# A change to a kernel

A Trainium2 kernel in raw Bass. Each change is traced through the code before it is run; then its result is given, and at the end why.

## The inputs

From the reference program:

~~~python
kernel_name = 'mk_seq_postln_d1_jaxref_r8_2f5ba0'
~~~

The reference program's inputs, by name, type and shape:

~~~text
L0_attn_hidden_states: float32 [2, 512, 512]
L0_attn_in_proj_w: float32 [18560, 512]
L0_attn_conv_w: float32 [10240, 1, 4]
L0_attn_conv_b: float32 [10240]
L0_attn_dt_bias: float32 [128]
L0_attn_A_log: float32 [128]
L0_attn_D: float32 [128]
L0_attn_norm_w: float32 [8192]
L0_attn_out_proj_w: float32 [512, 8192]
L0_ffn_w1: float32 [1376, 512]
L0_ffn_w3: float32 [1376, 512]
L0_ffn_w2: float32 [512, 1376]
L0_ffn_lora_A1: float32 [16, 512]
L0_ffn_lora_B1: float32 [1376, 16]
L0_ffn_lora_A3: float32 [16, 512]
L0_ffn_lora_B3: float32 [1376, 16]
L0_ffn_lora_A2: float32 [16, 1376]
L0_ffn_lora_B2: float32 [512, 16]
~~~

## The kernel

This version passes the check below. Parts that the changes do not touch are left out, as marked.

~~~python
import math
from contextlib import ExitStack
import concourse.bass as bass
from concourse import mybir
F32 = mybir.dt.float32
F32R = mybir.dt.float32r
ALU = mybir.AluOpType
ACT = mybir.ActivationFunctionType
AX = mybir.AxisListType
ds = bass.ds
P = 128
HID = 512
KH = HID // P
BATCH, LEN = 2, 512
TOK = BATCH * LEN
HEADS, HD, GROUPS = 128, 64, 8
DIN = HEADS * HD
TILES = DIN // P
TPG = TILES // GROUPS
# ... lines 20 to 25 left out
EPS = 1e-5
R = 16
FF = 1376
FT = FF // P
# ... lines 30 to 35 stand in the diff
    if c >= 2:
# ... lines 37 to 43 stand in the diff
        def sem(name):
            return ctx.enter_context(nc.semaphore(name))
        acum_scr = nc.dram_tensor("acum_scr", [HEADS, TOK], F32).ap()
        hT_hi = sb("hT_hi", [P, KH, TOK], F32R)
        hT_lo = sb("hT_lo", [P, KH, TOK], F32R)
        acc = sb("acc", [P, CH, HID])
# ... lines 50 to 56 left out
        wx_raw = sb("wx_raw", [P, KH, P])
        wz_raw = sb("wz_raw", [P, KH, P])
        wx_hi = sb("wx_hi", [P, KH, P], F32R)
# ... lines 60 to 70 left out
        CT = sb("CT", [P, TOK], stack=mix)
        B_tok = sb("B_tok", [P, BATCH, NST, P], stack=mix)
        G = sb("G", [P, CH, P], stack=mix)
        L = sb("L", [P, HPT, CH, P], stack=mix)
        xs = sb("xs", [P, CH, P], stack=mix)
        xsd = sb("xsd", [P, BATCH, NST, P], stack=mix)
        S = sb("S", [P, BATCH, NST, P], stack=mix)
# ... lines 78 to 83 left out
        wo_hi = sb("wo_hi", [P, TPG, HID], F32R, stack=mix)
        wo_lo = sb("wo_lo", [P, TPG, HID], F32R, stack=mix)
# ... lines 86 to 89 left out
        ysum = sb("ysum", [P, 2, P], stack=mix)
        convx = sb("convx", [P, PAIRS, TAPS + 1], stack=mix)
        convc = sb("convc", [P, GROUPS, TAPS + 1], stack=mix)
        D_sb = sb("D_sb", [P, TILES], stack=mix)
# ... lines 94 to 105 stand in the diff
        w2_lo = sb("w2_lo", [P, FA, HID], F32R)
        g_hi = sb("g_hi", [P, 2, FA, P], F32R)
        g_lo = sb("g_lo", [P, 2, FA, P], F32R)
        fin = sb("fin", [P, 2, HID])
        res = sb("res", [P, 2, HID])
        px = ctx.enter_context(nc.psum_tensor("px", [P, BATCH, LEN], F32))
        pz = ctx.enter_context(nc.psum_tensor("pz", [P, BATCH, LEN], F32))
        pd = ctx.enter_context(nc.psum_tensor("pd", [P, CH, P], F32))
# ... lines 114 to 122 stand in the diff
        s_par = sem("params_loaded")
        s_wdt = sem("wdt_loaded")
        s_wx = sem("wx_loaded")
        s_wz = sem("wz_loaded")
# ... lines 127 to 139 left out
        pe_t = sem("pe_x_turned")
# ... lines 141 to 150 left out
        wo_hi_ok = sem("wo_hi_ready")
# ... lines 152 to 157 left out
        th_z = sem("tanh_z_ready")
        l_relu = sem("L_exponent_ready")
        l_ok = sem("L_ready")
        dec_ok = sem("chunk_decay_ready")
        wst_ok = sem("state_decay_ready")
        e2_ok = sem("e2_ready")
        y_skip = sem("y_skip_written")
        yhi_ok = sem("y_hi_ready")
        yhi_early = sem("y_hi_chunk_0_but_last_tile")
        ysq_ok = sem("y_squared")
# ... lines 168 to 181 left out
        gl_ok = sem("L_times_G_ready")
        y_diag = sem("y_diag_written")
        e2_off = sem("carried_part_ready")
        ylo_ok = sem("y_lo_ready")
        ylo_early = sem("y_lo_chunk_0_but_last_tile")
        ysum_ok = sem("squares_of_tiles_summed")
        ms_ok = sem("mean_square_ready")
        acc_ok = sem("accumulated")
        c_half = sem("constants_set")
        wx_lo_ok = sem("wx_lo_ready")
        wz_lo_ok = sem("wz_lo_ready")
        wo_lo_ok = sem("wo_lo_ready")
        xsd_ok = sem("xsd_ready")
        acol_ok = sem("a_col_ready")
        wexp_ok = sem("state_decay_exponent_ready")
        y_add = sem("y_summed")
        y_ok = sem("y_gated")
        e2_free = sem("e2_free")
        rstd_ok = sem("rstd_ready")
        m_par = sem("mlp_lora_loaded")
        m_w1 = sem("mlp_w1_loaded")
        m_w3 = sem("mlp_w3_loaded")
        m_w2 = sem("mlp_w2_loaded")
        ln_st = sem("ln_stats")
        ln_mv = sem("ln_mean_var")
        ln_ve = sem("ln_var_eps")
        ln_r = sem("ln_rstd")
        ln_ok = sem("ln_done")
# ... lines 210 to 217 stand in the diff
        m_m2 = sem("mlp_w2_merged")
        m_hi1 = sem("mlp_w1_hi")
        m_hi3 = sem("mlp_w3_hi")
        m_hi2 = sem("mlp_w2_hi")
        m_lo1 = sem("mlp_w1_lo")
        m_lo3 = sem("mlp_w3_lo")
        m_lo2 = sem("mlp_w2_lo")
        m_h1 = sem("mlp_h1_product")
        m_h3 = sem("mlp_h3_product")
        m_th = sem("mlp_tanh")
# ... lines 228 to 230 left out
        m_ghi = sem("mlp_g_hi")
        m_glo = sem("mlp_g_lo")
        m_o = sem("mlp_out_product")
        m_r = sem("mlp_residual")
        def x_decayed(e, n):
            e.wait_ge(xs_ok, done(n + 1))
            e.wait_ge(wst_ok, done(n + 1))
# ... lines 238 to 243 left out
            i.then_inc(xsd_ok, 1)
# ... lines 245 to 249 left out
        def _(e):
# ... lines 251 to 284 left out
            def load_e2(n):
                e.wait_ge(e2_free, done(n))
# ... lines 287 to 290 left out
            def load_wo(n):
                e.wait_ge(wo_hi_ok, done(n))
                e.wait_ge(wo_lo_ok, done(n))
                e.dma_start(wo_raw[:, :], wo_d[ds(n, 1), :, :].rearrange("a p n -> (a p) n")).then_inc(s_wo, 16)
# ... lines 295 to 309 left out
            with e.Fori(0, GROUPS - 1) as g:
                group(g, False)
            group(GROUPS - 1, True)
# ... lines 313 to 322 stand in the diff
                else:
# ... lines 324 to 330 stand in the diff
                else:
# ... lines 332 to 338 stand in the diff
                else:
# ... lines 340 to 346 stand in the diff
            load_ff(FT, slice(FT * P, FF), FR)
            for c in range(CH):
                e.wait_ge(ln_ok, done(CH + c + 1))
                e.dma_start(out_d[c * P:(c + 1) * P, :], fin[:, c % 2, :]).then_inc(s_out[c % 2], 16)
            for s in s_out:
                e.wait_ge(s, 16 * CH // 2)
# ... lines 353 to 359 stand in the diff
                for b, k in steps:
                    t = slice(b * LEN, (b + 1) * LEN)
                    if before:
                        before(b, k)
                    e.matmul(ps[0:rows, b, :], w_hi[:, k, 0:rows], hT_hi[:, k, t], start=(k == 0), stop=False)
                    e.matmul(ps[0:rows, b, :], w_hi[:, k, 0:rows], hT_lo[:, k, t], start=False, stop=False)
                    mm = e.matmul(ps[0:rows, b, :], w_lo[:, k, 0:rows], hT_hi[:, k, t], start=False,
                                  stop=(k == KH - 1))
                return mm
            def project_x(m):
                e.wait_ge(wx_hi_ok, done(m + 1))
                e.wait_ge(wx_lo_ok, done(m + 1))
                e.wait_ge(taps, done(3 * m))
                project(px, wx_hi, wx_lo).then_inc(pe_x, 1)
            def project_z(m, n_z, n_c):
                e.wait_ge(wz_hi_ok, done(m + 1))
                e.wait_ge(wz_lo_ok, done(m + 1))
# ... lines 377 to 379 left out
            def project_z_end():
                project(pz, wz_hi, wz_lo, steps=STEPS[-1:]).then_inc(pe_z, 1)
# ... lines 382 to 398 left out
            for c in range(CH):
                mm = e.matmul(pd[:, c, :], xs[:, c, :], triu, start=True, stop=True)
            mm.then_inc(pe_cum, 1)
            e.wait_ge(dt_cp, done(2))
            for c in range(CH):
                mm = e.matmul(pw[:, c, :], triu, xs[:, c, :], start=True, stop=True)
            mm.then_inc(pe_cum, 1)
            def turn(n):
                for c in range(CH):
                    mm = e.transpose(pw[:, c, :], xT[:, c * P:(c + 1) * P], ident)
                mm.then_inc(pe_t, 1)
            def states(n):
                e.wait_ge(xsd_ok, done(n + 1))
                e.wait_ge(xs_ok, done(n + 1))
                for b in range(BATCH):
                    for c in range(NST):
                        mm = e.matmul(pw_st[:, b, c, :], B_tok[:, b, c, :], xsd[:, b, c, :],
                                      start=True, stop=True)
                mm.then_inc(pe_st, 1)
            def diag(n):
                e.wait_ge(gl_ok, done(HPT * (n + 1)))
                e.wait_ge(xs_ok, done(n + 1))
                e.wait_ge(y_diag, done(n))
                for c in range(CH):
                    for h in range(HPT):
                        mm = e.matmul(pd[h * HD:(h + 1) * HD, c, :], xs[:, c, h * HD:(h + 1) * HD], L[:, h, c, :],
                                      start=True, stop=True)
                mm.then_inc(pe_diag, 1)
            def off(n):
                e.wait_ge(rec, done(5 * (n + 1)))
                for b in range(BATCH):
                    for c in range(NST):
                        t = (b * CPB + c + 1) * P
                        mm = e.matmul(pw_st[:, b, c, :], S[:, b, c, :], CT[:, t:t + P], start=True, stop=True)
                mm.then_inc(pe_off, 1)
            def out_chunk(g, q, c, r):
                e.wait_ge(acc_ok, done(q - 1) if c >= 1 else done(q))
                if c == 0:
                    e.wait_ge(yhi_early, done(g + 1))
                    e.wait_ge(ylo_early, done(g + 1))
                for k in range(TPG):
                    if k == (TPG - 1 if c == 0 else 0):
                        e.wait_ge(yhi_ok, done(q + 1))
                        e.wait_ge(ylo_ok, done(q + 1))
                    e.matmul(po[:, r, :], y_hi[:, r, k, :], wo_hi[:, k, :], start=(k == 0), stop=False)
                    e.matmul(po[:, r, :], y_hi[:, r, k, :], wo_lo[:, k, :], start=False, stop=False)
                    mm = e.matmul(po[:, r, :], y_lo[:, r, k, :], wo_hi[:, k, :], start=False, stop=(k == TPG - 1))
                mm.then_inc(pe_out, 1)
            def squares(q, r):
                e.wait_ge(ysum_ok, done(q + 1))
# ... lines 449 to 470 stand in the diff
                e.wait_ge(m_m3, done(1))
                e.wait_ge(m_m2, done(1))
                for k in ks:
                    mm = e.transpose(turned[k][:, c, :], acc[:, c, k * P:(k + 1) * P], ident)
                mm.then_inc(m_t, 1)
            def group(g, last):
                m0, n0 = g * (TPG + 1), g * TPG
                e.wait_ge(x_ok, done(m0 + 1))
                e.wait_ge(ms_ok, done(g * CH))
                e.wait_ge(e2_off, done(n0))
                e.wait_ge(dt_cp, done(4))
                for c in range(CH):
                    mm = e.transpose(pw[:, c, :], xT[:, c * P:(c + 1) * P], ident)
                mm.then_inc(pe_tb, 1)
# ... lines 485 to 488 left out
                for c in range(CH):
                    mm = e.matmul(pw[:, c, :], xT[:, c * P:(c + 1) * P], CT[:, c * P:(c + 1) * P], start=True, stop=True)
                mm.then_inc(pe_g, 1)
                def wait_turn(k):
                    e.wait_ge(x_ok, done(m0 + k + 2))
                    e.wait_ge(g_ok, done(g + 1))
                    e.wait_ge(e2_off, done(n0 + k))
# ... lines 496 to 511 left out
                    project_z(m0 + TPG + 1, n0 + TPG, g + 1)
                states(n)
                if not last:
                    project_z_end()
# ... lines 516 to 527 stand in the diff
                e.wait_ge(wo_lo_ok, done(n + 1))
                e.wait_ge(e2_off, done(n + 1))
                e.wait_ge(y_diag, done(n + 1))
                for c in range(CH):
                    q = g * CH + c
                    out_chunk(g, q, c, c % 2)
                    if c % 2 == 0:
                        e.wait_ge(ms_ok, done(q))
# ... lines 536 to 544 left out
            e.wait_ge(acc_ok, done(GROUPS * CH - 1))
            e.wait_ge(ms_ok, done(GROUPS * CH - 1))
# ... lines 547 to 551 left out
            def h1(i, rows, before=None):
                e.wait_ge(m_hi1, done(i + 1))
                e.wait_ge(m_lo1, done(i + 1))
                e.wait_ge(m_si, done(i))
                project(px, wx_hi, wx_lo, rows, before=before).then_inc(m_h1, 1)
            def h3(i, rows, before=None):
                e.wait_ge(m_hi3, done(i + 1))
                e.wait_ge(m_lo3, done(i + 1))
                e.wait_ge(m_g, done(i))
                project(pz, wz_hi, wz_lo, rows, before=before).then_inc(m_h3, 1)
            def turned_wait(b, k):
                if k == 0:
                    e.wait_ge(m_xhi, done((b + 1) * KH))
                    e.wait_ge(m_xlo, done((b + 1) * KH))
            def ff(i, rows_next, first=False):
                def in_h1(b, k):
# ... lines 568 to 579 stand in the diff
                ff(i, P)
            ff(FT - 1, FR)
            h1(FT, FR)
            h3(FT, FR)
            e.wait_ge(m_hi2, done(FA))
            e.wait_ge(m_lo2, done(FA))
            for c in range(CH):
                r = c % 2
                e.wait_ge(m_ghi, done(g_parts(c, FT)))
                e.wait_ge(m_glo, done(g_parts(c, FT)))
                if c >= 2:
                    e.wait_ge(m_r, done(c - 1))
                for i in range(FA):
                    rows = P if i < FT else FR
                    if i == FT:
                        e.wait_ge(m_ghi, done(g_parts(c, FA)))
                        e.wait_ge(m_glo, done(g_parts(c, FA)))
                    e.matmul(po[:, r, :], g_hi[0:rows, r, i, :], w2_hi[0:rows, i, :], start=(i == 0), stop=False)
                    e.matmul(po[:, r, :], g_hi[0:rows, r, i, :], w2_lo[0:rows, i, :], start=False, stop=False)
                    mm = e.matmul(po[:, r, :], g_lo[0:rows, r, i, :], w2_hi[0:rows, i, :], start=False,
                                  stop=(i == FA - 1))
                mm.then_inc(m_o, 1)
# ... lines 602 to 608 stand in the diff
                e.wait_ge(pe_x, done(m))
                e.activation(wx_hi[:, :, :], wx_raw[:, :, :], ACT.Copy).then_inc(wx_hi_ok, 1)
            def split_z(m):
                e.wait_ge(s_wz, 16 * (m + 1))
                e.wait_ge(pe_z, done(m))
                e.activation(wz_hi[:, :, :], wz_raw[:, :, :], ACT.Copy).then_inc(wz_hi_ok, 1)
            def first_tap(m, n_c):
# ... lines 616 to 618 left out
                e.activation(u[:, :].rearrange("p (b t) -> p b t", b=BATCH), px[:, :, :], ACT.Identity,
                             bias=convx[:, ds(m, 1), TAPS], scale=convx[:, ds(m, 1), TAPS - 1]).then_inc(tap0, 1)
            def first_tap_c(g):
                e.wait_ge(pe_z, done(g * (TPG + 1) + 1))
                e.wait_ge(x_ok, done(g * (TPG + 1) + 1))
                e.activation(u[:, :].rearrange("p (b t) -> p b t", b=BATCH), pz[:, :, :], ACT.Identity,
                             bias=convc[:, ds(g, 1), TAPS], scale=convc[:, ds(g, 1), TAPS - 1]).then_inc(tap0c, 1)
            def tanh_x(m, n, n_g):
                e.wait_ge(taps, done(3 * (m + 1)))
                e.wait_ge(pe_t, done(n))
# ... lines 629 to 649 left out
            def decay_exps(n):
# ... lines 651 to 655 left out
                e.wait_ge(l_relu, done(n + 1))
                for h in range(HPT):
                    e.activation(L[:, h, :, :], L[:, h, :, :], ACT.Exp, scale=-1.0).then_inc(l_ok, 1)
            def decay_start(n):
                e.wait_ge(s_e2, 16 * HPT * (n + 1))
                e.activation(e2[:, :, :], e2[:, :, :], ACT.Exp).then_inc(e2_ok, 1)
            def skip(n, m):
                e.wait_ge(x_ok, done(m + 1))
                e.wait_ge(y_ok, done(n))
                e.activation(yt[:, :], xT[:, :], ACT.Copy, scale=D_sb[:, ds(n, 1)]).then_inc(y_skip, 1)
            def wo_split(n, k):
                e.wait_ge(s_wo, 16 * (n + 1))
                e.activation(wo_raw[:, :], wo_raw[:, :], ACT.Copy, scale=nw_sb[:, ds(n, 1)]).then_inc(wo_scaled, 1)
                e.wait_ge(wo_scaled, done(n + 1))
                e.activation(wo_hi[:, ds(k, 1), :], wo_raw[:, :], ACT.Copy).then_inc(wo_hi_ok, 1)
            def prepare_early(q, n):
                e.wait_ge(y_ok, done(n))
                e.wait_ge(pe_out, done(q))
                e.activation(y_hi[:, 0, 0:TPG - 1, :], y[:, 0:TPG - 1, 0:P], ACT.Copy).then_inc(yhi_early, 1)
            def prepare(q, c, n_end):
                r = c % 2
                src = y[:, :, c * P:(c + 1) * P]
                if c == 0:
                    e.wait_ge(y_ok, done(n_end))
                    k = slice(TPG - 1, TPG)
                else:
                    e.wait_ge(pe_out, done(q - 1))
                    k = slice(0, TPG)
# ... lines 684 to 689 stand in the diff
                e.activation(wx_hi[:, :, 0:rows], wx_raw[:, :, 0:rows], ACT.Copy).then_inc(m_hi1, 1)
            def ff_split_3(i, rows):
                e.wait_ge(m_m3, done(i + 1))
                e.wait_ge(m_h3, done(i))
                e.activation(wz_hi[:, :, 0:rows], wz_raw[:, :, 0:rows], ACT.Copy).then_inc(m_hi3, 1)
            for k in range(KH):
                e.wait_ge(s_h[k], 16)
                e.activation(hT_hi[:, k, :], y[:, k, :], ACT.Copy).then_inc(h_hi_ok, 1)
                if k == 0:
                    e.wait_ge(s_wdt, 16)
                    e.activation(y_hi[:, 0, 0:KH, :], wo_raw[:, :].rearrange("p (k n) -> p k n", k=KH),
                                 ACT.Copy).then_inc(wdt_hi_ok, 1)
# ... lines 702 to 707 left out
            e.wait_ge(c_half, done(2))
# ... lines 709 to 723 left out
            def group(g, last):
# ... lines 725 to 743 left out
                wo_split(n - 1, TPG - 1)
                decay_start(n - 1)
                if not last:
# ... lines 747 to 752 stand in the diff
                    prepare(g * CH + c, c, n)
                    if not last and c == 0:
                        first_tap_c(g + 1)
                    if not last and c == 1:
                        decay_exps(n)
                    if not last and c == 2:
                        tanh_c(g + 1)
# ... lines 760 to 765 stand in the diff
                        first_tap(m + 1, g + 2)
                        split_x(m + 2)
                if not last:
# ... lines 769 to 774 left out
            def ff_split_2(i, at, rows):
                e.wait_ge(m_m2, done(i + 1))
                e.activation(w2_hi[0:rows, at, :], wo_raw[0:rows, :], ACT.Copy).then_inc(m_hi2, 1)
            def ff_tanh(i, rows):
                e.wait_ge(m_h1, done(i + 1))
                e.wait_ge(m_si, done(i))
                e.activation(th[0:rows, :].rearrange("p (b t) -> p b t", b=BATCH), px[0:rows, :, :], ACT.Tanh,
                             scale=0.5).then_inc(m_th, 1)
            for b in range(BATCH):
                for k in range(KH):
                    seen = (CPB, CH - 1 + CPB)[k // 2] if b == 0 else (CH + CPB, 2 * CH)[k // 2]
                    e.wait_ge(m_t, done(seen))
                    t = slice(b * LEN, (b + 1) * LEN)
                    e.activation(hT_hi[:, k, t].rearrange("p (c n) -> p c n", n=P), turned[k][:, b * CPB:(b + 1) * CPB, :],
                                 ACT.Copy).then_inc(m_xhi, 1)
            e.wait_ge(acc_ok, done(GROUPS * CH))
            ff_split_2(0, ds(0, 1), P)
# ... lines 792 to 797 stand in the diff
            ff_split_1(FT, FR)
            ff_split_3(FT, FR)
            ff_split_2(FT, ds(FT, 1), FR)
            def high(c, f):
                e.activation(g_hi[:, c % 2, f, :], gT[:, f, c * P:(c + 1) * P], ACT.Copy).then_inc(m_ghi, 1)
            e.wait_ge(m_g, done(FT))
            high(0, slice(0, FT))
            high(1, slice(0, FT))
            ff_tanh(FT, FR)
            e.wait_ge(m_g, done(FA))
            e.wait_ge(m_z, done(1))
            high(0, slice(FT, FA))
            high(1, slice(FT, FA))
            for c in range(2, CH):
                e.wait_ge(m_o, done(c - 1))
                high(c, slice(0, FA))
        @block.vector
        def _(e):
            for s in (h_lo_ok, wdt_lo_ok, par_ok, sp, dt_cp, taps, tapsc, x_ok, c_ok, z_ok, btok_ok, g_ok, xs_ok, rec,
                      gl_ok, y_diag, e2_off, ylo_ok, ylo_early, ysum_ok, ms_ok, acc_ok, ln_st, ln_mv, ln_ve, ln_ok, m_xlo, m_m1, m_m3,
                      m_m2, m_si, m_g, m_glo, m_r):
                e.sem_inc(s, 1)
            def add_taps(ps, w, step, base, which):
                u3 = u[:, :].rearrange("p (b t) -> p b t", b=BATCH)
                for i in which:
                    back = BACK[i]
                    if i:
                        e.wait_ge(step, done(base + i))
                    e.scalar_tensor_tensor(u3[:, :, back:LEN], ps[:, :, 0:LEN - back], w(TAPS - 1 - back),
                                           u3[:, :, back:LEN], ALU.mult, ALU.add).then_inc(step, 1)
            def taps_x(m, which=(0, 1, 2)):
                e.wait_ge(tap0, done(m + 1))
                add_taps(px, lambda i: convx[:, ds(m, 1), i], taps, 3 * m, which)
            def taps_c(g, which=(0, 1, 2)):
                e.wait_ge(tap0c, done(g + 1))
                add_taps(pz, lambda i: convc[:, ds(g, 1), i], tapsc, 3 * g, which)
# ... lines 834 to 839 left out
            def silu_z(n, k):
                e.wait_ge(th_z, done(n + 1))
                s3 = y[:, ds(k, 1), :].rearrange("p a (b t) -> p (a b) t", b=BATCH)
                e.scalar_tensor_tensor(s3, s3, 1.0, pz[:, :, :], ALU.add, ALU.mult).then_inc(z_ok, 1)
            def take_b(g):
                e.wait_ge(pe_tb, done(g + 1))
                e.wait_ge(pe_st, done(g * TPG))
                e.tensor_copy(B_tok[:, :, :, :],
                              pw[:, :, :].rearrange("p (b c) n -> p b c n", b=BATCH)[:, :, 0:NST, :]).then_inc(btok_ok, 1)
# ... lines 849 to 935 left out
            def step(ins):
                nonlocal n_sp
                n_sp += 1
                ins.then_inc(sp, 1)
                e.wait_ge(sp, done(n_sp))
# ... lines 941 to 959 left out
            e.tensor_copy(dt_tok[:, :, :], pw[:, :, :]).then_inc(dt_cp, 1)
# ... lines 961 to 964 left out
            e.tensor_copy(a_tok[:, :, :], pw[:, :, :]).then_inc(dt_cp, 1)
# ... lines 966 to 970 left out
            def norm1(c):
                e.wait_ge(acc_ok, done((GROUPS - 1) * CH + c + 1))
                e.bn_stats(stats[:, c, :], acc[:, c, :]).then_inc(ln_st, 1)
                e.wait_ge(ln_st, done(c + 1))
                e.bn_aggr(mv[:, c, :], stats[:, c, :]).then_inc(ln_mv, 1)
                e.wait_ge(ln_mv, done(c + 1))
                e.tensor_scalar(ve[:, c:c + 1], mv[:, c, 1:2], EPS, None, ALU.add).then_inc(ln_ve, 1)
            def norm1_end(c):
                e.wait_ge(ln_r, done(c + 1))
                e.tensor_scalar(acc[:, c, :], acc[:, c, :], mv[:, c, 0:1], rln[:, c:c + 1], ALU.subtract,
                                ALU.mult).then_inc(ln_ok, 1)
            def low_h(b, k):
                e.wait_ge(m_xhi, done(b * KH + k + 1))
                t = slice(b * LEN, (b + 1) * LEN)
# ... lines 985 to 999 stand in the diff
                m0, n0 = g * (TPG + 1), g * TPG
                silu_z(n0, 0)
                e.wait_ge(pe_g, done(g + 1))
                e.wait_ge(gl_ok, done(n0 * HPT))
                e.tensor_tensor(G[:, :, :], pw[:, :, :], triu.unsqueeze(1).to_broadcast([P, CH, P]),
# ... lines 1005 to 1022 left out
                    x_dt(n)
                if not last:
                    taps_x(m)
                recur(n)
                if last:
                    prepare_early(g)
                y_direct(n)
                if not last:
                    silu_x(m)
                y_carried(n)
                gate_last(n)
                if not last:
                    prepare_early(g)
                for c in range(CH):
# ... lines 1037 to 1044 left out
                    if not last and c == 3:
                        silu_c(g + 1)
                    if not last and c >= 5:
                        taps_x(m + 1, (c - 5,))
# ... lines 1049 to 1056 stand in the diff
                        norm1(c - 1)
                if not last:
                    e.wait_ge(ysum_ok, done((g + 1) * CH))
                    e.sem_inc(e2_free, 1)
# ... lines 1061 to 1076 left out
            def gate_1(i, rows):
                e.wait_ge(m_th, done(i + 1))
                e.wait_ge(m_g, done(i))
                u3 = u[0:rows, :].rearrange("p (b t) -> p b t", b=BATCH)
                e.scalar_tensor_tensor(u3, th[0:rows, :].rearrange("p (b t) -> p b t", b=BATCH), 1.0, px[0:rows, :, :],
                                       ALU.add, ALU.mult).then_inc(m_si, 1)
            def gate_3(i, at, rows):
                u3 = u[0:rows, :].rearrange("p (b t) -> p b t", b=BATCH)
                e.wait_ge(m_h3, done(i + 1))
                e.wait_ge(m_si, done(i + 1))
                e.tensor_tensor(gT[0:rows, at, :].rearrange("p a (b t) -> p (a b) t", b=BATCH), u3, pz[0:rows, :, :],
# ... lines 1088 to 1096 stand in the diff
            step(FT - 1, FR)
            def low(c, f):
                r = c % 2
                e.wait_ge(m_ghi, done(g_parts(c, f.stop)))
                if c >= 2:
                    e.wait_ge(m_o, done(c - 1))
                e.tensor_tensor(g_lo[:, r, f, :], gT[:, f, c * P:(c + 1) * P], g_hi[:, r, f, :].bitcast(F32),
                                ALU.subtract).then_inc(m_glo, 1)
            low(0, slice(0, FT))
            low(1, slice(0, FT))
            gate_1(FT, FR)
            gate_3(FT, ds(FT, 1), FR)
            low(0, slice(FT, FA))
            low(1, slice(FT, FA))
            for c in range(CH):
                r = c % 2
                e.wait_ge(m_o, done(c + 1))
                e.scalar_tensor_tensor(res[:, r, :], po[:, r, :], 0.5, acc[:, c, :], ALU.mult, ALU.add).then_inc(m_r, 1)
                if c + 2 < CH:
                    low(c + 2, slice(0, FA))
                e.wait_ge(m_r, done(c + 1))
                e.bn_stats(stats[:, c, :], res[:, r, :]).then_inc(ln_st, 1)
                e.wait_ge(ln_st, done(CH + c + 1))
                e.bn_aggr(mv[:, c, :], stats[:, c, :]).then_inc(ln_mv, 1)
                e.wait_ge(ln_mv, done(CH + c + 1))
                e.tensor_scalar(ve[:, c:c + 1], mv[:, c, 1:2], EPS, None, ALU.add).then_inc(ln_ve, 1)
                e.wait_ge(ln_r, done(CH + c + 1))
                if c >= 2:
                    e.wait_ge(s_out[r], 16 * (c // 2))
                e.tensor_scalar(fin[:, r, :], res[:, r, :], mv[:, c, 0:1], rln[:, c:c + 1], ALU.subtract,
# ... lines 1127 to 1133 stand in the diff
            e.memset(hv[:, 3:4], 0.5 * math.log(2.0)).then_inc(c_half, 1)
            e.wait_ge(c_half, done(2))
            def low_x(m):
                e.wait_ge(wx_hi_ok, done(m + 1))
                e.tensor_tensor(wx_lo[:, :, :], wx_raw[:, :, :], wx_hi[:, :, :].bitcast(F32),
                                ALU.subtract).then_inc(wx_lo_ok, 1)
            def low_z(m):
                e.wait_ge(wz_hi_ok, done(m + 1))
                e.tensor_tensor(wz_lo[:, :, :], wz_raw[:, :, :], wz_hi[:, :, :].bitcast(F32),
                                ALU.subtract).then_inc(wz_lo_ok, 1)
            def low_o(n, k):
                e.wait_ge(wo_hi_ok, done(n + 1))
                e.tensor_tensor(wo_lo[:, ds(k, 1), :], wo_raw[:, :].unsqueeze(1), wo_hi[:, ds(k, 1), :].bitcast(F32),
                                ALU.subtract).then_inc(wo_lo_ok, 1)
            def exponents(n):
                e.wait_ge(l_relu, done(n))
                e.tensor_copy(a_col[:, :, :], a_tok[:, :, ds(n * HPT, HPT)]).then_inc(acol_ok, 1)
                e.wait_ge(acol_ok, done(n + 1))
                e.wait_ge(s_ab, 16 * (n + 1))
                e.wait_ge(wst_ok, done(n))
                e.tensor_tensor(w_exp[:, :, :], Ab[:, :, P - 1::P].rearrange("p h c -> p c h"), a_col[:, :, :],
                                ALU.subtract).then_inc(wexp_ok, 1)
            def gated(n, k):
                e.wait_ge(y_diag, done(n + 1))
                e.wait_ge(e2_off, done(n + 1))
                yk = yt[:, :].rearrange("p (b t) -> p b t", b=BATCH)[:, :, P:LEN]
                ev = e2[:, :, :].rearrange("p (b c) n -> p b (c n)", b=BATCH)[:, :, P:LEN]
                e.tensor_tensor(yk, yk, ev, ALU.add).then_inc(y_add, 1)
                e.wait_ge(y_add, done(n + 1))
# ... lines 1163 to 1172 stand in the diff
            def ff_low_2(i, at, rows):
                e.wait_ge(m_hi2, done(i + 1))
                e.tensor_tensor(w2_lo[0:rows, at, :], wo_raw[0:rows, :].unsqueeze(1), w2_hi[0:rows, at, :].bitcast(F32),
                                ALU.subtract).then_inc(m_lo2, 1)
            def ln_root(i, c):
                e.wait_ge(ln_ve, done(i + 1))
                e.tensor_tensor(rln[:, c:c + 1], ve[:, c:c + 1], halfneg[:, c:c + 1], ALU.pow).then_inc(ln_r, 1)
# ... lines 1180 to 1186 left out
            def group(g, last):
# ... lines 1188 to 1198 left out
                if not last:
                    x_decayed(e, n - 1)
                    low_x(m + 1)
# ... lines 1202 to 1207 stand in the diff
                        ln_root(c - 1, c - 1)
                    e.wait_ge(ms_ok, done(q + 1))
                    e.tensor_tensor(rstd[:, c:c + 1], ms[:, c:c + 1], halfneg[:, c:c + 1], ALU.pow).then_inc(rstd_ok, 1)
# ... lines 1211 to 1217 stand in the diff
                group(g, False)
            group(GROUPS - 1, True)
            e.wait_ge(acc_ok, done(GROUPS * CH))
# ... lines 1221 to 1229 stand in the diff
def kernel(L0_attn_hidden_states, L0_attn_in_proj_w, L0_attn_conv_w, L0_attn_conv_b, L0_attn_dt_bias, L0_attn_A_log,
           L0_attn_D, L0_attn_norm_w, L0_attn_out_proj_w, L0_ffn_w1, L0_ffn_w3, L0_ffn_w2, L0_ffn_lora_A1,
           L0_ffn_lora_B1, L0_ffn_lora_A3, L0_ffn_lora_B3, L0_ffn_lora_A2, L0_ffn_lora_B2):
    import numpy as np
    import concourse.bacc as bacc
    from concourse.bass_utils import run_bass_kernel_spmd
    h = np.asarray(L0_attn_hidden_states).reshape(TOK, HID)
    w = np.asarray(L0_attn_in_proj_w)
    NB = GROUPS * P
    tiles = w[0:2 * DIN + 2 * NB].reshape(-1, P, KH, P).transpose(0, 3, 2, 1).reshape(-1, P, KH * P)
    z_t, x_t, B_t, C_t = np.split(tiles, [TILES, 2 * TILES, 2 * TILES + GROUPS])
    left = np.concatenate([B_t[:, None], x_t.reshape(GROUPS, TPG, P, KH * P)], 1).reshape(PAIRS, P, KH * P)
    right = np.concatenate([C_t[:, None], z_t.reshape(GROUPS, TPG, P, KH * P)], 1).reshape(PAIRS, P, KH * P)
    pair = np.stack([left, right], 1)
    pair = np.concatenate([pair, pair[0:1]], 0)
    wdt = w[2 * DIN + 2 * NB:].reshape(HEADS, KH, P).transpose(2, 1, 0).reshape(P, KH * P)
    conv = np.concatenate([np.asarray(L0_attn_conv_w)[:, 0, :], np.asarray(L0_attn_conv_b)[:, None]], 1)
    conv = conv.reshape(-1, P, TAPS + 1)
    x_c, B_c, C_c = np.split(conv, [TILES, TILES + GROUPS])
# ... lines 1249 to 1254 stand in the diff
        D=np.repeat(np.asarray(L0_attn_D), HD).reshape(TILES, P).T,
# ... lines 1256 to 1264 stand in the diff
    for name, a in arrays.items():
        given[f"in_{name}"] = np.ascontiguousarray(a)
        args.append(nc.dram_tensor(f"in_{name}", list(a.shape), F32, kind="ExternalInput").ap())
    out = nc.dram_tensor("out_0", [TOK, HID], F32, kind="ExternalOutput").ap()
    build(nc, *args, out)
    r = run_bass_kernel_spmd(nc, [given], core_ids=[0])
    return np.asarray(r.results[0]["out_0"]).reshape(BATCH, LEN, HID)
~~~

## The check

Each version is built for the chip and then run in the instruction-level simulator with its race detector on. The run must end, and the outputs must be finite and agree with the reference within bounds. A version can fail by a data race, a semaphore race, a deadlock, NaN or inf, wrong values, a read of memory that it has not written, or a refusal by the build. The simulator fills memory that was never written with NaN and refuses most reads of bytes that still belong to an earlier tile.

## Change 1, to the kernel above

~~~diff
--- before.py
+++ after.py
@@ -30,6 +30,8 @@
 FR = FF - FT * P
 FA = FT + 1
 LORA_SCALE = 2.0
+LG = 2 * R
+LK = 3 * LG
 def done(n):
     return n + 1
 def g_parts(c, tiles):
@@ -37,7 +39,7 @@
         return 4 + c - 1
     return c + 1 if tiles <= FT else c + 3
 def build(nc, hT_d, h_d, wpair_d, wdt_d, convx_d, convc_d, dtb_d, alog_d, D_d, nw_d, wo_d, const_d,
-          w1T_d, w3T_d, w2T_d, A1_d, B1T_d, A3_d, B3T_d, A2_d, B2T_d, out_d):
+          w1T_d, w3T_d, w2T_d, base_d, fac_d, out_d):
     with ExitStack() as ctx:
         def sb(name, shape, dt=F32, stack=ctx):
             return stack.enter_context(nc.sbuf_tensor(name, shape, dt))
@@ -94,12 +96,10 @@
         nw_sb = sb("nw_sb", [P, TILES], stack=mix)
         hv = sb("hv", [HEADS, 4], stack=mix)
         mix.close()
-        A1 = sb("A1", [R, HID])
-        A3 = sb("A3", [R, HID])
-        B2T = sb("B2T", [R, HID])
-        b1 = sb("b1", [R, P])
-        b3 = sb("b3", [R, P])
-        a2 = sb("a2", [R, P])
+        base_raw = sb("base_raw", [LK, 2 * HID])
+        fac_raw = sb("fac_raw", [LK, 3 * P])
+        base = sb("base", [LK, 2 * HID], F32R)
+        fac = sb("fac", [LK, 3 * P], F32R)
         th = sb("th", [P, TOK])
         gT = sb("gT", [P, FA, TOK])
         w2_hi = sb("w2_hi", [P, FA, HID], F32R)
@@ -114,9 +114,8 @@
         pw = ctx.enter_context(nc.psum_tensor("pw", [P, CH, P], F32))
         pw_st = pw[:, 0:BATCH * NST, :].rearrange("p (b c) n -> p b c n", b=BATCH)
         po = pd[:, :, :].rearrange("p (r a) n -> p r (a n)", r=2)
-        merge_ps0 = (px[:, 0, :].rearrange("p (k n) -> p k n", k=KH), px[:, 1, :].rearrange("p (k n) -> p k n", k=KH),
-                     pz[:, 0, :])
-        merge_ps = pw[:, 0:KH, :], pw[:, KH:2 * KH, :], po[:, 0, :]
+        merge_ps0 = px[:, :, :].rearrange("p b (k n) -> p (b k) n", n=2 * P), pz[:, 0, :]
+        merge_ps = pw[:, :, :].rearrange("p (k a) n -> p k (a n)", a=2), po[:, 0, :]
         turned = (px[:, :, :].rearrange("p b (c n) -> p (b c) n", n=P), pz[:, :, :].rearrange("p b (c n) -> p (b c) n", n=P),
                   pd, pw)
         s_h = [sem(f"hT_{k}_loaded") for k in range(KH)]
@@ -210,8 +209,12 @@
         m_t = sem("mlp_x_turned")
         m_xhi = sem("mlp_x_hi")
         m_xlo = sem("mlp_x_lo")
-        m_l1 = sem("mlp_lora1_product")
-        m_l3 = sem("mlp_lora3_product")
+        m_fac = sem("mlp_lora_tile_loaded")
+        m_bhi = sem("mlp_lora_shared_hi")
+        m_blo = sem("mlp_lora_shared_lo")
+        m_fhi = sem("mlp_lora_tile_hi")
+        m_flo = sem("mlp_lora_tile_lo")
+        m_l13 = sem("mlp_lora13_product")
         m_l2 = sem("mlp_lora2_product")
         m_m1 = sem("mlp_w1_merged")
         m_m3 = sem("mlp_w3_merged")
@@ -313,10 +316,11 @@
             e.wait_ge(l_relu, done(TILES))
             e.wait_ge(dec_ok, done(TILES))
             e.wait_ge(wexp_ok, done(TILES))
-            e.dma_start(A1[:, :], A1_d).then_inc(m_par, 16)
-            e.dma_start(A3[:, :], A3_d).then_inc(m_par, 16)
-            e.dma_start(B2T[:, :], B2T_d).then_inc(m_par, 16)
+            e.dma_start(base_raw[:, :], base_d).then_inc(m_par, 16)
             def load_ff(i, f, rows, first=False):
+                e.wait_ge(m_fhi, done(i))
+                e.wait_ge(m_flo, done(i))
+                e.dma_start(fac_raw[:, :], fac_d[:, ds(i, 1), :].rearrange("p a n -> p (a n)")).then_inc(m_fac, 16)
                 if first:
                     e.wait_ge(wx_hi_ok, done(PAIRS + 1))
                     e.wait_ge(wx_lo_ok, done(PAIRS + 1))
@@ -324,7 +328,6 @@
                     e.wait_ge(m_hi1, done(i))
                     e.wait_ge(m_lo1, done(i))
                 e.dma_start(wx_raw[:, :, 0:rows], w1T_d.rearrange("(k p) f -> p k f", p=P)[:, :, f]).then_inc(m_w1, 16)
-                e.dma_start(b1[:, 0:rows], B1T_d[:, f]).then_inc(m_w1, 16)
                 if first:
                     e.wait_ge(wz_hi_ok, done(PAIRS + 1))
                     e.wait_ge(wz_lo_ok, done(PAIRS + 1))
@@ -332,7 +335,6 @@
                     e.wait_ge(m_hi3, done(i))
                     e.wait_ge(m_lo3, done(i))
                 e.dma_start(wz_raw[:, :, 0:rows], w3T_d.rearrange("(k p) f -> p k f", p=P)[:, :, f]).then_inc(m_w3, 16)
-                e.dma_start(b3[:, 0:rows], B3T_d[:, f]).then_inc(m_w3, 16)
                 if first:
                     e.wait_ge(wo_hi_ok, done(TILES))
                     e.wait_ge(wo_lo_ok, done(TILES))
@@ -340,7 +342,6 @@
                     e.wait_ge(m_hi2, done(i))
                     e.wait_ge(m_lo2, done(i))
                 e.dma_start(wo_raw[0:rows, :], w2T_d[f, :]).then_inc(m_w2, 16)
-                e.dma_start(a2[:, 0:rows], A2_d[:, f]).then_inc(m_w2, 16)
             load_ff(0, slice(0, P), P, first=True)
             with e.Fori(1, FT) as i:
                 load_ff(i, ds(i * P, P), P)
@@ -353,7 +354,7 @@
         @block.tensor
         def _(e):
             for s in (pe_dt, pe_dtT, pe_cum, pe_x, pe_z, pe_tb, pe_g, pe_t, pe_st, pe_diag, pe_off, pe_var, pe_out,
-                      m_t, m_l1, m_l3, m_l2, m_h1, m_h3, m_o):
+                      m_t, m_l13, m_l2, m_h1, m_h3, m_o):
                 e.sem_inc(s, 1)
             STEPS = [(b, k) for b in range(BATCH) for k in range(KH)]
             def project(ps, w_hi, w_lo, rows=P, steps=STEPS, before=None):
@@ -449,22 +450,17 @@
                 e.matmul(pw[:, r * CH // 2, 0:2], ysum[:, r, :], ones,
                          start=True, stop=True).then_inc(pe_var, 1)
             project_x(1)
-            def lora_1(i, rows, ps):
-                e.wait_ge(m_w1, 32 * (i + 1))
-                e.wait_ge(m_m1, done(i))
-                for k in range(KH):
-                    mm = e.matmul(ps[:, k, 0:rows], A1[:, k * P:(k + 1) * P], b1[:, 0:rows], start=True, stop=True)
-                mm.then_inc(m_l1, 1)
-            def lora_3(i, rows, ps):
-                e.wait_ge(m_w3, 32 * (i + 1))
+            def lora_13(i, ps):
+                e.wait_ge(m_fhi, done(i + 1))
+                e.wait_ge(m_flo, done(i + 1))
                 e.wait_ge(m_m3, done(i))
                 for k in range(KH):
-                    mm = e.matmul(ps[:, k, 0:rows], A3[:, k * P:(k + 1) * P], b3[:, 0:rows], start=True, stop=True)
-                mm.then_inc(m_l3, 1)
+                    mm = e.matmul(ps[:, k, :], base[:, k * P:(k + 1) * P], fac[:, 0:2 * P], start=True, stop=True)
+                mm.then_inc(m_l13, 1)
             def lora_2(i, rows, ps):
-                e.wait_ge(m_w2, 32 * (i + 1))
                 e.wait_ge(m_m2, done(i))
-                e.matmul(ps[0:rows, :], a2[:, 0:rows], B2T[:, :], start=True, stop=True).then_inc(m_l2, 1)
+                e.matmul(ps[0:rows, :], fac[:, 2 * P:2 * P + rows], base[:, HID:2 * HID],
+                         start=True, stop=True).then_inc(m_l2, 1)
             def turn_h(c, ks):
                 e.wait_ge(ln_ok, done(c + 1))
                 e.wait_ge(m_m1, done(1))
@@ -516,12 +512,12 @@
                 diag(n)
                 off(n)
                 if last:
-                    e.wait_ge(m_par, 16 * 3)
+                    e.wait_ge(m_bhi, done(1))
+                    e.wait_ge(m_blo, done(1))
                     e.wait_ge(taps, done(3 * PAIRS))
                     e.wait_ge(z_ok, done(TILES))
-                    lora_1(0, P, merge_ps0[0])
-                    lora_3(0, P, merge_ps0[1])
-                    lora_2(0, P, merge_ps0[2])
+                    lora_13(0, merge_ps0[0])
+                    lora_2(0, P, merge_ps0[1])
                 if not last:
                     project_x(m0 + TPG + 2)
                 e.wait_ge(wo_hi_ok, done(n + 1))
@@ -568,12 +564,11 @@
                     if first:
                         turned_wait(b, k)
                     if (b, k) == (1, 0):
-                        lora_1(i + 1, rows_next, merge_ps[0])
+                        lora_13(i + 1, merge_ps[0])
                 def in_h3(b, k):
                     if (b, k) == (1, 0):
-                        lora_2(i + 1, rows_next, merge_ps[2])
+                        lora_2(i + 1, rows_next, merge_ps[1])
                 h1(i, P, in_h1)
-                lora_3(i + 1, rows_next, merge_ps[1])
                 h3(i, P, in_h3)
             ff(0, P, first=True)
             with e.Fori(1, FT - 1) as i:
@@ -602,7 +597,7 @@
         @block.scalar
         def _(e):
             for s in (h_hi_ok, wdt_hi_ok, wx_hi_ok, wz_hi_ok, wo_scaled, wo_hi_ok, dt_exp, a_exp, tap0, tap0c, th_x, th_c,
-                      th_z, l_relu, l_ok, dec_ok, wst_ok, e2_ok, y_skip, yhi_ok, yhi_early, ysq_ok, m_xhi, m_hi1, m_hi3, m_hi2, m_th, m_ghi):
+                      th_z, l_relu, l_ok, dec_ok, wst_ok, e2_ok, y_skip, yhi_ok, yhi_early, ysq_ok, m_xhi, m_bhi, m_fhi, m_hi1, m_hi3, m_hi2, m_th, m_ghi):
                 e.sem_inc(s, 1)
             def split_x(m):
                 e.wait_ge(s_wx, 16 * (m + 1))
@@ -684,6 +679,15 @@
                 e.activation(y_hi[:, r, k, :], src[:, k, :], ACT.Copy).then_inc(yhi_ok, 1)
                 e.wait_ge(ysum_ok, done(q))
                 e.activation(e2[:, :, :], src, ACT.Square).then_inc(ysq_ok, 1)
+            def split_base():
+                e.wait_ge(m_par, 16)
+                e.wait_ge(pe_t, done(TILES))
+                e.wait_ge(y_skip, done(TILES))
+                e.activation(base[:, :], base_raw[:, :], ACT.Copy).then_inc(m_bhi, 1)
+            def split_fac(i):
+                e.wait_ge(m_fac, 16 * (i + 1))
+                e.wait_ge(m_l2, done(i))
+                e.activation(fac[:, :], fac_raw[:, :], ACT.Copy).then_inc(m_fhi, 1)
             def ff_split_1(i, rows):
                 e.wait_ge(m_m1, done(i + 1))
                 e.wait_ge(m_h1, done(i))
@@ -747,6 +751,9 @@
                     tanh_x(m, n, g + 1)
                     split_z(m + 1)
                 prepare_early(g * CH, n - 1)
+                if last:
+                    split_base()
+                    split_fac(0)
                 if not last:
                     decay_args(n)
                 for c in range(CH):
@@ -760,6 +767,7 @@
                     if last and c == 1:
                         e.wait_ge(pe_x, done(PAIRS))
                         e.wait_ge(pe_z, done(PAIRS))
+                        split_fac(1)
                         ff_split_1(0, P)
                         ff_split_3(0, P)
                     if not last and c == 4:
@@ -792,6 +800,7 @@
             with e.Fori(0, FT - 1) as i:
                 ff_tanh(i, P)
                 ff_split_1(i + 1, P)
+                split_fac(i + 2)
                 ff_split_3(i + 1, P)
                 ff_split_2(i + 1, ds(i + 1, 1), P)
             ff_tanh(FT - 1, P)
@@ -985,15 +994,17 @@
                 e.tensor_tensor(hT_lo[:, k, t].rearrange("p (c n) -> p c n", n=P), turned[k][:, b * CPB:(b + 1) * CPB, :],
                                 hT_hi[:, k, t].bitcast(F32).rearrange("p (c n) -> p c n", n=P),
                                 ALU.subtract).then_inc(m_xlo, 1)
-            def merge_13(i, rows, ps1, ps3):
-                e.wait_ge(m_l1, done(i + 1))
-                e.scalar_tensor_tensor(wx_raw[:, :, 0:rows], ps1[:, :, 0:rows], LORA_SCALE, wx_raw[:, :, 0:rows],
+            def merge_13(i, rows, ps):
+                e.wait_ge(m_l13, done(i + 1))
+                e.wait_ge(m_w1, 16 * (i + 1))
+                e.scalar_tensor_tensor(wx_raw[:, :, 0:rows], ps[:, :, 0:rows], LORA_SCALE, wx_raw[:, :, 0:rows],
                                        ALU.mult, ALU.add).then_inc(m_m1, 1)
-                e.wait_ge(m_l3, done(i + 1))
-                e.scalar_tensor_tensor(wz_raw[:, :, 0:rows], ps3[:, :, 0:rows], LORA_SCALE, wz_raw[:, :, 0:rows],
+                e.wait_ge(m_w3, 16 * (i + 1))
+                e.scalar_tensor_tensor(wz_raw[:, :, 0:rows], ps[:, :, P:P + rows], LORA_SCALE, wz_raw[:, :, 0:rows],
                                        ALU.mult, ALU.add).then_inc(m_m3, 1)
             def merge_2(i, rows, ps):
                 e.wait_ge(m_l2, done(i + 1))
+                e.wait_ge(m_w2, 16 * (i + 1))
                 e.scalar_tensor_tensor(wo_raw[0:rows, :], ps[0:rows, :], LORA_SCALE, wo_raw[0:rows, :],
                                        ALU.mult, ALU.add).then_inc(m_m2, 1)
             def group(g, last):
@@ -1049,8 +1060,8 @@
                     if c >= 1:
                         accumulate(q - 1, c - 1)
                     if last and c == 0:
-                        merge_13(0, P, *merge_ps0[0:2])
-                        merge_2(0, P, merge_ps0[2])
+                        merge_13(0, P, merge_ps0[0])
+                        merge_2(0, P, merge_ps0[1])
                     if last and c >= 2:
                         norm1_end(c - 2)
                     if last and c >= 1:
@@ -1088,9 +1099,9 @@
                                 ALU.mult).then_inc(m_g, 1)
             e.wait_ge(m_z, done(1))
             def step(i, rows_next):
-                merge_13(i + 1, rows_next, *merge_ps[0:2])
+                merge_13(i + 1, rows_next, merge_ps[0])
                 gate_1(i, P)
-                merge_2(i + 1, rows_next, merge_ps[2])
+                merge_2(i + 1, rows_next, merge_ps[1])
                 gate_3(i, ds(i, 1), P)
             with e.Fori(0, FT - 1) as i:
                 step(i, P)
@@ -1127,7 +1138,7 @@
                                 ALU.mult).then_inc(ln_ok, 1)
         @block.gpsimd
         def _(e):
-            for s in (c_half, wx_lo_ok, wz_lo_ok, wo_lo_ok, xsd_ok, acol_ok, wexp_ok, y_add, y_ok, e2_free, rstd_ok, ln_r, m_lo1,
+            for s in (c_half, wx_lo_ok, wz_lo_ok, wo_lo_ok, xsd_ok, acol_ok, wexp_ok, y_add, y_ok, e2_free, rstd_ok, ln_r, m_blo, m_flo, m_lo1,
                       m_lo3, m_lo2, m_z):
                 e.sem_inc(s, 1)
             e.memset(halfneg[:, :], -0.5).then_inc(c_half, 1)
@@ -1163,10 +1174,19 @@
                 e.sem_inc(e2_free, 1)
                 e.wait_ge(z_ok, done(n + 1))
                 e.tensor_tensor(y[:, ds(k, 1), :], y[:, ds(k, 1), :], yt[:, :].unsqueeze(1), ALU.mult).then_inc(y_ok, 1)
-            def ff_low_13(i, rows):
+            def low_base():
+                e.wait_ge(m_bhi, done(1))
+                e.tensor_tensor(base[2 * LG:3 * LG, :], base_raw[2 * LG:3 * LG, :], base[2 * LG:3 * LG, :].bitcast(F32),
+                                ALU.subtract).then_inc(m_blo, 1)
+            def low_fac(i):
+                e.wait_ge(m_fhi, done(i + 1))
+                e.tensor_tensor(fac[LG:2 * LG, :], fac_raw[LG:2 * LG, :], fac[LG:2 * LG, :].bitcast(F32),
+                                ALU.subtract).then_inc(m_flo, 1)
+            def ff_low_1(i, rows):
                 e.wait_ge(m_hi1, done(i + 1))
                 e.tensor_tensor(wx_lo[:, :, 0:rows], wx_raw[:, :, 0:rows], wx_hi[:, :, 0:rows].bitcast(F32),
                                 ALU.subtract).then_inc(m_lo1, 1)
+            def ff_low_3(i, rows):
                 e.wait_ge(m_hi3, done(i + 1))
                 e.tensor_tensor(wz_lo[:, :, 0:rows], wz_raw[:, :, 0:rows], wz_hi[:, :, 0:rows].bitcast(F32),
                                 ALU.subtract).then_inc(m_lo3, 1)
@@ -1202,6 +1222,9 @@
                     low_z(m + 1)
                     exponents(n)
                 low_o(n - 1, TPG - 1)
+                if last:
+                    low_base()
+                    low_fac(0)
                 for c in range(CH):
                     q = g * CH + c
                     if last and c >= 1:
@@ -1211,7 +1234,9 @@
                     if not last and c == 5:
                         low_x(m + 2)
                     if last and c == 1:
-                        ff_low_13(0, P)
+                        low_fac(1)
+                        ff_low_1(0, P)
+                        ff_low_3(0, P)
                 if last:
                     ln_root(CH - 1, CH - 1)
             with e.Fori(0, GROUPS - 1) as g:
@@ -1221,9 +1246,12 @@
             e.memset(gT[:, FT, :], 0.0).then_inc(m_z, 1)
             ff_low_2(0, ds(0, 1), P)
             with e.Fori(1, FT) as i:
-                ff_low_13(i, P)
+                ff_low_1(i, P)
+                low_fac(i + 1)
+                ff_low_3(i, P)
                 ff_low_2(i, ds(i, 1), P)
-            ff_low_13(FT, FR)
+            ff_low_1(FT, FR)
+            ff_low_3(FT, FR)
             ff_low_2(FT, ds(FT, 1), FR)
             for c in range(CH):
                 ln_root(CH + c, c)
@@ -1249,6 +1277,15 @@
     convx = np.concatenate([B_c[:, None], x_c.reshape(GROUPS, TPG, P, TAPS + 1)], 1).reshape(PAIRS, P, TAPS + 1)
     eye = np.eye(P, dtype=np.float32)
     const = np.concatenate([eye, np.triu(np.ones((P, P), np.float32)), np.ones((P, 2), np.float32)], 1)
+    base = np.zeros((LG, 2 * HID), np.float32)
+    base[0:R, 0:HID], base[R:LG, 0:HID] = np.asarray(L0_ffn_lora_A1), np.asarray(L0_ffn_lora_A3)
+    base[0:R, HID:] = np.asarray(L0_ffn_lora_B2).T
+    fac = np.zeros((LG, FA, 3 * P), np.float32)
+    def by_tile(a):
+        return np.pad(a, ((0, 0), (0, FA * P - FF))).reshape(R, FA, P)
+    fac[0:R, :, 0:P] = by_tile(np.asarray(L0_ffn_lora_B1).T)
+    fac[R:LG, :, P:2 * P] = by_tile(np.asarray(L0_ffn_lora_B3).T)
+    fac[0:R, :, 2 * P:] = by_tile(np.asarray(L0_ffn_lora_A2))
     arrays = dict(
         hT=h.T, h=h, wpair=pair, wdt=wdt, convx=convx.transpose(1, 0, 2), convc=C_c.transpose(1, 0, 2),
         dtb=np.asarray(L0_attn_dt_bias).reshape(HEADS, 1), alog=np.asarray(L0_attn_A_log).reshape(HEADS, 1),
@@ -1256,9 +1293,7 @@
         nw=np.asarray(L0_attn_norm_w).reshape(TILES, P).T,
         wo=np.asarray(L0_attn_out_proj_w).T.reshape(TILES, P, HID), const=const,
         w1T=np.asarray(L0_ffn_w1).T, w3T=np.asarray(L0_ffn_w3).T, w2T=np.asarray(L0_ffn_w2).T,
-        A1=np.asarray(L0_ffn_lora_A1), B1T=np.asarray(L0_ffn_lora_B1).T,
-        A3=np.asarray(L0_ffn_lora_A3), B3T=np.asarray(L0_ffn_lora_B3).T,
-        A2=np.asarray(L0_ffn_lora_A2), B2T=np.asarray(L0_ffn_lora_B2).T,
+        base=np.tile(base, (3, 1)), fac=np.tile(fac, (3, 1, 1)),
     )
     nc = bacc.Bacc("TRN2", target_bir_lowering=False, num_devices=1)
     given, args = {}, []
~~~

### Trace

1. Hunks in order.
- Constants: `LG` = 32, `LK` = 96; `FT` = 10, `FR` = 96, `FA` = 11.
- `build` takes `base_d`, `fac_d` in place of six LoRA inputs.
- SBUF: `A1`, `A3`, `B2T`, `b1`, `b3`, `a2` go; `base_raw`, `base` [96, 1024] and `fac_raw`, `fac` [96, 384] come, first after `mix.close()`.
- PSUM: `merge_ps0[0]` is all of `px` as [128, 4, 256], `merge_ps[0]` all of `pw`.
- Semaphores: `m_fac`, `m_bhi`, `m_blo`, `m_fhi`, `m_flo`, `m_l13` replace `m_l1`, `m_l3`.
- Sync: one load of `base_raw`; `load_ff` loads `fac_raw` on `m_fac`; `m_w1`, `m_w3`, `m_w2` get 16 per tile.
- Tensor: `lora_13` replaces `lora_1` and `lora_3`; `lora_2` reads `fac`, `base`; calls in the last group and in `ff`.
- Scalar: `split_base`, `split_fac` and four call sites.
- Vector: `merge_13`, `merge_2` take over the `m_w*` waits.
- GpSimd: `low_base`, `low_fac`, `ff_low_13` split in two.
- Host: `base`, `fac` packed and tiled three times.

2. Is the product right? Row blocks of `base` are hi, hi, lo (`low_base` rewrites rows 64:96); of `fac` hi, lo, hi (`low_fac` rewrites rows 32:64). The 96-row contraction gives hi·hi + hi·lo + lo·hi. In each block rows 0:16 carry A1 against B1T in columns 0:128, rows 16:32 A3 against B3T in columns 128:256, zeros elsewhere. `merge_13` reads `ps[:, :, 0:rows]` and `ps[:, :, P:P + rows]`, which match. For `lora_2`, rows 16:32 are zero on both sides. Tile 10 is padded by 11·128 − 1376 = 32 columns. The values agree.

3. Legality. Each `ps[:, k, :]` is 256 fp32, 1 KiB: k = 0, 1 in one bank, k = 2, 3 in the next; none crosses a bank. All have `start=True, stop=True`; the Trainium skill, "PSUM — Partial Sum Buffer", states that a first matmul clears bits and leaves data, so k = 1 does not spoil k = 0. The GpSimd operands are in SBUF, all three starting at partition 64, or all at 32, with 32 partitions. The DMAs go F32 to F32. Both matmul operands are F32R on partitions 0:96; for a 96-row F32R contraction the Trainium skill does not say more, and a refusal cannot be derived.

4. Space per partition. Old: 3·2048 + 3·512 = 7680 bytes. New: 2·4096 + 2·1536 = 11264 bytes. Growth is 3584 bytes; the mixer stack is partly left out, so no total can be formed.

5. Counts. Preset semaphores start at 1 and `done(n)` = n + 1; `m_bhi`, `m_fhi`, `m_blo`, `m_flo`, `m_l13` are all in preset lists. `split_fac` runs for 0, 1, then i + 2 for i = 0..8: tiles 0..10, eleven. `low_fac` runs for 0, 1, then i + 1 for i = 1..9: eleven. `lora_13` runs for 0, then i + 1 for `ff(0)`..`ff(9)`: eleven. `m_fac` reaches 176 = 16·11. Load i + 1 waits for `m_fhi`, `m_flo` at `done(i + 1)`, so one `fac_raw` DMA is in flight at a time.

6. Is `fac` overwritten under a reader? `split_fac(i)` waits `m_l2 >= done(i)`, the completion of `lora_2(i - 1)`. The same skill page states that matmuls start and complete in program order, so `lora_13(i - 1)` has finished too. `low_fac(i - 1)` is behind `m_fac`, whose load waited on `m_flo`. `lora_2(i)` has no wait on `fac`, but `lora_13(i)` waited on the same queue before it and `split_fac(i + 1)` needs `lora_2(i)`. Closed.

7. Removed waits. `m_w1`, `m_w3`, `m_w2` reappear at 16·(i + 1) in the merges, where the raw tiles are first touched. `lora_13` drops `m_m1` and keeps `m_m3 >= done(i)`. It now overwrites the columns that the first instruction of `merge_13(i - 1)` read. That instruction stands before the `m_m3` one in VectorE's strict FIFO; also `h1(i - 1)`, which encloses the call, waits `m_hi1`, itself behind `m_m1 >= done(i)`. For i = 0 there is no earlier merge.

8. Deadlock in the last group? Scalar reaches `split_base` after `prepare_early`, which needs `pe_out >= done(q)` from the group before. It waits `m_par`, `pe_t`, `y_skip` at `done(TILES)`; TensorE waits `m_bhi` after `off(n)`, past the turns. `wo_split` precedes `split_base` on Scalar and `low_o` precedes `low_base` on GpSimd. `split_fac(1)` at c == 1 needs `lora_2(0)` and load 1. Load 1 follows `load_ff(0)`, which waits `wx_lo_ok` at `done(PAIRS + 1)` and `wo_lo_ok` at `done(TILES)`; TensorE's `lora_13(0)` needs only the `fac` load that comes first. GpSimd's `low_fac(1)` follows `rstd_ok` of chunk 1. No cycle shows.

9. Deadlock in the loop? Scalar trip i: `split_fac(i + 2)` needs `lora_2(i + 1)` inside `h3(i)`, which needs `m_hi3`, `m_lo3` of tile i (earlier trip) and `m_m2` of tile i. It also needs load i + 2, behind `load_ff(i + 1)`, whose last wait is `m_lo2 >= done(i + 1)`: `ff_low_2(i)`, after `ff_split_2(i)` of the earlier trip. At i = 0 that is `ff_split_2(0)` before the loop; at i = 8 it is tile 10's load after `ff_low_2(8)`. GpSimd trip j waits `split_fac(j + 1)` of Scalar trip j − 1. The chains end.

10. Reuse of the mixer's bytes. The four new tensors take the first 11264 bytes after `mix.close()`, against 7680 before, so the overlap with released mixer tensors widens. The DMAs write bytes 0..4095 (`base_raw`) and 4096..5631 (`fac_raw`) behind the unchanged waits `l_relu`, `dec_ok`, `wexp_ok` at `done(TILES)`. The old loads covered 0..6143 on 16 partitions behind those same waits; the range is inside it, now on 96 partitions. `base` at 5632..9727 and `fac` at 9728..11263 are written by Scalar behind `pe_t` and `y_skip` at `done(TILES)`, which are the last readers of `xT` (`turn`, `skip`). The head of the mixer stack is in lines left out, so which tensors lie there is not shown. If `xT` ends before byte 11264, the next tensor's readers decide; the printed `CT` is read by `off(n)`, and `split_base` has no `pe_off` wait of its own. It follows `prepare_early(g * CH, n - 1)`, whose `y_ok >= done(n - 1)` covers tiles only up to n − 2, not the last. With `Ab` of two heads (8192 bytes) first and a 4096-byte `xT` next, 12288 bytes would hold all four; the waits fit that layout, which the printed lines do not confirm.

11. Shifted tensors. `th`, `gT` and the rest move by 3584 bytes. Their first writers sit behind `acc_ok >= done(GROUPS * CH)` on Scalar and GpSimd, after the mixer's end; Vector's gates follow `m_z` and `m_th`.

12. Weighing. No fault follows from the printed lines: counts match, chains end, values agree. The riskiest new access is Scalar's write of `base` and `fac` into released mixer bytes, closed as far as shown by `e.wait_ge(pe_t, done(TILES))` and `e.wait_ge(y_skip, done(TILES))`. A race there, or a refusal over space or the 96-row F32R operands, remains possible. The forecast is a pass.

Verdict before the run: it passes the check (chance of passing: 66 in 100).

### Result

The version failed with a data race.

~~~text
RaceCondition: Serialization hazard (Pool instruction with Q7 core 4 reading SBUF partitions 64-79 then Pool instruction with Q7 core 0 reading SBUF partitions 64-79): the earlier instruction is Pool instruction #639 and engine Pool is only synchronized with Pool instructions through #638 when the current instruction issues; two Q7 cores both reading, or both writing, the same 16 SBUF partitions at the same time can corrupt data and hang the Pool engine (seen on trn2 hardware). Make the Pool engine wait for the earlier instruction's completion before it issues the current one.
Earlier instruction:
I-4382 :  PL TensorTensor wait:S[wo_hi_ready]>=65 out=[dt.float32r@wo_lo_set+3584:[[4096, 128], [1, 512]]] in=[dt.float32@wo_raw_set:[[512, 128], [1, 512]], dt.float32@wo_hi_set+3584:[[4096, 128], [1, 512]]] op=AluOpType.subtract  update:S[wo_lo_ready]++1
Current instruction:
I-4384 :  PL TensorTensor wait:S[mlp_lora_shared_hi]>=2 out=[dt.float32r@base_set+65536:[[1024, 32], [1, 1024]]] in=[dt.float32@base_raw_set+65536:[[1024, 32], [1, 1024]], dt.float32@base_set+65536:[[1024, 32], [1, 1024]]] op=AluOpType.subtract  update:S[mlp_lora_shared_lo]++1
~~~

## Trying a fix

Pool #639 is `low_o(n - 1, TPG - 1)`, on partitions 0-127; its core 4 reads 64-79. The current instruction is `low_base()`, whose operands start at partition 64, so its core 0 reads 64-79. It waits only for `m_bhi`; Pool is synchronized through #638. The change's `base[2 * LG:3 * LG, :]` starts this. `low_fac` has the same slip at partition 32: its cores 0 and 1 read 32-63, which full instructions give to cores 2 and 3, after chunk 1's `rstd` and after `ff_low_1(i)`. Full instructions following `low_fac(1)` and the loop's `low_fac(i + 1)` clash in reverse. One repair is to complete Pool's earlier work before each shifted access and that access before full work resumes. Waits on `wo_lo_ok`, `rstd_ok`, `m_lo1`, `m_blo` and `m_flo` do so, keeping the operand layout.

~~~diff
--- before.py
+++ after.py
@@ -1176,11 +1176,14 @@
                 e.tensor_tensor(y[:, ds(k, 1), :], y[:, ds(k, 1), :], yt[:, :].unsqueeze(1), ALU.mult).then_inc(y_ok, 1)
             def low_base():
+                e.wait_ge(wo_lo_ok, done(TILES))
                 e.wait_ge(m_bhi, done(1))
                 e.tensor_tensor(base[2 * LG:3 * LG, :], base_raw[2 * LG:3 * LG, :], base[2 * LG:3 * LG, :].bitcast(F32),
                                 ALU.subtract).then_inc(m_blo, 1)
+                e.wait_ge(m_blo, done(1))
             def low_fac(i):
                 e.wait_ge(m_fhi, done(i + 1))
                 e.tensor_tensor(fac[LG:2 * LG, :], fac_raw[LG:2 * LG, :], fac[LG:2 * LG, :].bitcast(F32),
                                 ALU.subtract).then_inc(m_flo, 1)
+                e.wait_ge(m_flo, done(i + 1))
             def ff_low_1(i, rows):
                 e.wait_ge(m_hi1, done(i + 1))
@@ -1235,4 +1238,5 @@
                         low_x(m + 2)
                     if last and c == 1:
+                        e.wait_ge(rstd_ok, done(q + 1))
                         low_fac(1)
                         ff_low_1(0, P)
@@ -1248,4 +1252,5 @@
             with e.Fori(1, FT) as i:
                 ff_low_1(i, P)
+                e.wait_ge(m_lo1, done(i + 1))
                 low_fac(i + 1)
                 ff_low_3(i, P)
~~~

Each shifted Pool access now stands between waits for completed Pool work. Counts fit: `wo_lo_ok` ends at 65, `rstd_ok` gains one per chunk, `m_lo1` one per tile, and `m_flo` reaches `done(i + 1)` after `low_fac(i)`. Every wait names an increment already issued on the same queue, so no new cycle arises, and no space is added. The remaining risk is a hidden fault in reused mixer bytes or a later matmul; a pass is likelier. Chance of passing: 82 in 100.

The patched version passed the check.

The pass confirms that the added waits order the Pool work; the patched version was not run on a chip. It cures the fault and keeps the change whole, at the price of overlap between Q7 cores around the two helpers. No run tested any one wait alone. The `m_blo` wait is likely spare: `low_fac(0)` uses the same two cores on other partitions, and its `m_flo` wait follows.

## Why change 1 failed

The deciding rule comes from the message: two different Q7 cores must not both read, or both write, the same 16 SBUF partitions at once, even in different tensors. A core's partitions are counted from the operand's start, so queue order gives no protection once that start moves.

`low_o` also stands in the passing kernel. Its printed GpSimd neighbours there start at partition 0, so each partition keeps one core.

The message says that the overlap was seen on trn2 hardware to corrupt data and hang the engine; whether the cores meet depends on timing.

The trace in hindsight. Step 3 closed the new GpSimd instructions on legality alone: "all three starting at partition 64, or all at 32, with 32 partitions". It took equal starts within one instruction as enough. Step 8 saw two of the pairs, "`low_o` precedes `low_base` on GpSimd" and "`low_fac(1)` follows `rstd_ok` of chunk 1", but asked only about deadlock. No step asked what completes one Pool instruction before its neighbour issues.

The diff prints `low_o(n - 1, TPG - 1)` directly above `low_base()`, with no `wo_lo_ok` wait between them. These helpers were the first printed GpSimd instructions to start above partition 0.

Step 12's "No fault follows from the printed lines" is false. The values of step 2 and the counts of steps 4 and 5 hold. The risk ranked first, Scalar's writes into released mixer bytes, is left as it was in the patched version, which passes the simulator check.

To carry over. When a change adds a GpSimd instruction whose operands start at a partition other than 0, list the GpSimd instructions around it, before and after, that touch the same partitions in any tensor. Count the cores of each from its own operands' start. Where two different cores would both read, or both write, the same 16 partitions, check that a wait that implies the earlier instruction's completion, or an explicit drain of GpSimd, stands between the two; queue order does not. Two instructions that give each shared partition to the same core need no such wait for this rule.
